# A change to a kernel

A Trainium2 kernel in raw Bass. Each change is traced through the code before it is run; then its result is given, and at the end why.

## The inputs

From the reference program:

~~~python
kernel_name = 'mk_decoder_preln_d1_seqx_r8_9a05ab'
~~~

The reference program's inputs, by name, type and shape:

~~~text
x: float32 [4, 256, 256]
ctx_512: float32 [4, 256, 64]
L0_attn_Wq: float32 [256, 1024]
L0_attn_Wk: float32 [256, 2048]
L0_attn_Wv: float32 [256, 2048]
L0_attn_Wb: float32 [256, 16]
L0_attn_Wa: float32 [256, 8]
L0_attn_A_log: float32 [8]
L0_attn_dt_bias: float32 [8]
L0_attn_conv_q_w: float32 [1024, 1, 4]
L0_attn_conv_k_w: float32 [2048, 1, 4]
L0_attn_conv_v_w: float32 [2048, 1, 4]
L0_attn_Wg: float32 [256, 1024]
L0_attn_norm_w: float32 [128]
L0_attn_Wo: float32 [1024, 256]
L0_xattn_Wq: float32 [64, 64]
L0_xattn_Wk: float32 [64, 64]
L0_xattn_gamma_raw: float32 []
L0_ffn_gate_w: float32 [8, 256]
L0_ffn_base_gate_up: float32 [256, 1408]
L0_ffn_base_down: float32 [704, 256]
L0_ffn_expert_gate_up: float32 [8, 256, 1408]
L0_ffn_expert_down: float32 [8, 704, 256]
~~~

## The kernel

This version passes the check below. Parts that the changes do not touch are left out, as marked.

~~~python
from contextlib import ExitStack
import numpy as np
import concourse.bass as bass
from concourse import mybir
F32 = mybir.dt.float32
ALU = mybir.AluOpType
ACT = mybir.ActivationFunctionType
P = 128
BATCH, SEQ, HID = 4, 256, 256
T = BATCH * SEQ
KT_H = HID // P
TT_N = T // P
HEADS, DH = 8, 128
STEPS = 64
CH = SEQ // STEPS
MU = 2 * STEPS
BC = BATCH * CH
NB = 32
BLOCKS = MU // NB
# ... lines 20 to 23 left out
TOPK = int(SEQ * 0.3)
ROUNDS = -(-TOPK // 8)
LN_EXP = "natural_log_exp_and_others"
# ... lines 27 to 50 left out
    out["tiles"] = np.broadcast_to(np.arange(SLOT_TILES), (P, SLOT_TILES))
    out["filled"] = np.broadcast_to(P * np.arange(TT_N), (P, TT_N))
    return {k: v.astype(np.float32) for k, v in out.items()}
MASKS = mask_table()
MASK_AT = {}
# ... lines 56 to 60 left out
def some(v):
    return not isinstance(v, int) or v > 0
class Head:
    def __init__(self, h, par, use):
        self.h, self.par, self.use = h, par, use
def run_heads(step):
    head = lambda h: Head(h, h % 2, h // 2) if 0 <= h < HEADS else None
    for s in range(HEADS + 3):
        step(head(s), head(s - 1), head(s - 2), head(s - 3))
def number(A, B, C, E):
# ... lines 71 to 107 stand in the diff
    return out
ORDER = order_table()
AT_ORDER = list(ORDER)
# ... lines 111 to 113 left out
def attention(nc, ctx, t, dram):
    sb, sem = t["sb"], t["sem"]
    masks, gam, gwT = t["masks"], t["gam"], t["gwT"]
    def mask(name, first=0, rows=P):
        at, n = MASK_AT[name]
        return masks[first:first + rows, at:at + n]
    ident, ones = mask("ident"), mask("ones")
    eps, one = (mask("scal")[:, i:i + 1] for i in (3, 4))
# ... lines 122 to 131 left out
    g_sb = sb("g_sb", [P, HEADS, BC // 2])
# ... lines 133 to 140 left out
    sh = [sb(f"sh{i}", [P, 4, BC]) for i in range(2)]
    kT = [sb(f"kT{i}", [P, BATCH, CH, MU]) for i in range(2)]
    qE = [sb(f"qE{i}", [P, BATCH, CH, STEPS]) for i in range(2)]
    vtok = [sb(f"vtok{i}", [P, BATCH, CH, DH]) for i in range(2)]
    mq = [sb(f"mq{i}", [P, BATCH, CH, STEPS]) for i in range(2)]
    gate = [sb(f"gate{i}", [P, T]) for i in range(2)]
    R = sb("R", [P, BATCH, DH])
    U = R
    S = sb("S", [P, BATCH, DH])
# ... lines 150 to 153 left out
    kend = sb("kend", [P, BATCH, CH - 1, DH])
# ... lines 155 to 158 left out
    minus_beta = sb("minus_beta", [P, BC])
# ... lines 160 to 162 left out
    kq = sb("kq", [P, BC, MU + STEPS])
    kraw, qraw = kq[:, :, 0:MU], kq[:, :, MU:MU + STEPS]
    dx = sb("dx", [P, BC, STEPS])
# ... lines 166 to 172 stand in the diff
    P32 = sb("P32", [P, BC, NB])
    XP = sb("XP", [P, BC, STEPS])
    blk = sb("blk", [P, NB, NB])
# ... lines 176 to 181 stand in the diff
    zt = vraw[:, 512:512 + 384].rearrange("p (i n) -> p i n", i=3)
    flat = [w[:, :, :, :].rearrange("p b c n -> p (b c n)") for w in (kT[1], vtok[1], TT[1])]
    hT, kcT = flat[0][0:CTX, 0:T], flat[0][0:CTX, T:2 * T]
    qcT, ctok = flat[1][0:CTX, 0:T], flat[1][:, T:T + 512]
    wqk, wqkT = flat[1][0:CTX, T + 512:T + 640], flat[1][0:CTX, T + 640:T + 768]
# ... lines 187 to 192 stand in the diff
    t["slots_zeroed"] = slots_zeroed
    xn = kq[:, :, :].rearrange("p m c -> p (m c)")[:, 0:2 * T].rearrange("p (n d) -> p n d", n=TT_N)
# ... lines 195 to 222 left out
    g_done = sem("g_done")
# ... lines 224 to 232 left out
    sh_done = sem("sh_done")
    proj_done = sem("proj_done")
    evac_done = sem("evac_done")
# ... lines 236 to 243 stand in the diff
    norm_mm = sem("norm_mm")
    turn_done = sem("turn_done")
# ... lines 246 to 251 left out
    qe_done = sem("qe_done")
    b_mm = sem("b_mm")
    at_done = sem("at_done")
    qk_used = sem("qk_used")
    kend_done = sem("kend_done")
# ... lines 257 to 260 left out
    p64_done = sem("p64_done")
    tt_done = sem("tt_done")
# ... lines 263 to 265 left out
    inv_step = sem("inv_step")
    inv_done = sem("inv_done")
# ... lines 268 to 273 stand in the diff
    u_done = sem("u_done")
    o_mm = sem("o_mm")
    o_done = sem("o_done")
    s_mm = sem("s_mm")
# ... lines 278 to 282 left out
    acc_done = sem("acc_done")
# ... lines 284 to 288 left out
    raised = {"pe": [o_mm, oss_mm, u_mm], "dve": [acc_done, og_step], "act": [osq_done]}
    def raise_once(eng, who):
# ... lines 291 to 297 stand in the diff
            was, wh, wn = AT_ORDER[at]
            pe.wait_ge(left[was], PER_HEAD[was] * wh + wn + 1 + (1 if was == "out" else 0))
    def item_done(eng, kind, h, n):
        eng.wait_ge(b_mm, ORDER[kind, h, n] + 1)
# ... lines 302 to 304 left out
    def sync_program(sp):
# ... lines 306 to 310 left out
        sp.dma_start(rows[:, 0, :], dram["A_log"].rearrange("(a n) -> a n", a=1).to_broadcast([P, HEADS])).then_inc(small_in, 16)
        sp.dma_start(rows[:, 1, :], dram["dt_bias"].rearrange("(a n) -> a n", a=1).to_broadcast([P, HEADS])).then_inc(small_in, 16)
        for i, (w, j) in enumerate((("cq", 0), ("ck", 0), ("ck", 1), ("cv", 0), ("cv", 1))):
            src = dram[w].rearrange("(j h p) a k -> j p h (a k)", p=P, h=HEADS)[j]
# ... lines 315 to 344 left out
        blocks = a_blocks.rearrange("(p x) -> p x", x=NB * NB)
        solved = inverses.rearrange("(p r k i) -> k p r i", k=2, r=HALF, i=NB)
        back = inverses.rearrange("(n q r i) -> q r n i", n=BC, q=BLOCKS, r=NB)
        def gather(B):
            for u in range(2):
                sp.wait_ge(at_done, 8 * B.h + 4 * u + 4)
                for q in range(BLOCKS):
                    rows_ = slice(q * NB, (q + 1) * NB)
                    sp.dma_start(diag[q][:, 8 * u:8 * u + 8, :], aT[rows_, 2 * u:2 * u + 2, :, rows_].rearrange("p b c n -> p (b c) n")).then_inc(a_out, 16)
# ... lines 354 to 374 stand in the diff
                sp.wait_ge(at_done, 8 * HEADS)
                sp.wait_ge(qk_used, 8 * HEADS)
                sp.wait_ge(qe_done, 2 * HEADS)
# ... lines 378 to 381 left out
            if A:
                if A.h >= 2:
                    sp.wait_ge(b_mm, ORDER["gate", A.h - 2, 1] + 1)
                sp.dma_start(wg[A.par][:, :, :], dram["Wg"].rearrange("(k p) (h n) -> h p k n", p=P, n=DH)[A.h]).then_inc(wg_in[A.par], 16)
            if C:
# ... lines 387 to 394 stand in the diff
        run_heads(step)
    PROJ = [1, 2, 0, 3, 4]
    def context_products(pe, first, end):
        mm = nc.tensor.matmul
        if first == 0:
            pe.wait_ge(ctx_in, 48)
        for i in range(first, end):
            bank = bankC[i % 2]
# ... lines 403 to 421 left out
    def context_copies(act, first, end):
        dst = [hT[:, 0:512], hT[:, 512:T], wqkT, qcT[:, 0:512], qcT[:, 512:T], kcT[:, 0:512], kcT[:, 512:T]] \
            + [simout[:, i * 512:(i + 1) * 512] for i in range(4)]
        for i, d in list(enumerate(dst))[first:end]:
            act.wait_ge(ctx_mm, i + 1)
            rows_, cols = d.shape[0], d.shape[1]
            nc.scalar.activation(d, bankC[i % 2][0:rows_, 0:cols], ACT.Copy).then_inc(ctx_used, 1)
    def tensor_program(pe):
        mm = nc.tensor.matmul
# ... lines 431 to 438 left out
        def gate_logits():
            pe.wait_ge(small_in, 16 * 10)
            pe.wait_ge(xnt_done, 4)
            for n in range(BC // 2):
                for kt in range(KT_H):
                    for i, bc in enumerate((n, n + BC // 2)):
                        last = mm(bankN[i * STEPS:(i + 1) * STEPS, n * 24:(n + 1) * 24], xnT[:, kt, bc * STEPS:(bc + 1) * STEPS], wab[:, kt, :],
                                  start=kt == 0, stop=kt == 1)
# ... lines 447 to 454 stand in the diff
                    out = bankC[i][:, k * 64:(k + 1) * 64]
                    if k < 3:
                        last = mm(out, mask(("cum", "rest", "ones")[k], i * STEPS, STEPS), gf[half_, :], start=True, stop=True)
                    else:
                        for j, m in enumerate(("even", "odd")):
                            last = mm(out, mask(m, i * STEPS, STEPS), beta_sb[half_, j, :, :].rearrange("p h n -> p (h n)"),
                                      start=j == 0, stop=j == 1)
            last.then_inc(scal_mm, 1)
        def proj(A, p):
# ... lines 464 to 470 left out
            for kt in range(KT_H):
                last = mm(bankA[p % 2][:, :], wbuf[A.par][:, kt, wblk, :], xnT[:, kt, (p % 2) * 512:(p % 2 + 1) * 512],
                          start=kt == 0, stop=kt == 1)
            last.then_inc(proj_done, 1)
        def gates(B, i, bank):
            if i == 0:
                pe.wait_ge(wg_in[B.par], 16 * (B.use + 1))
# ... lines 478 to 488 stand in the diff
                pe.wait_ge(osums_turned, A.h - 2)
            elif i == 0 and A.h:
                pe.wait_ge(sums_done, 6 * A.h)
            elif i == 0:
                pe.wait_ge(sp_step, 1)
            if i == 4:
                pe.wait_ge(sums_done, 6 * A.h + 4)
            at = i % 4 * P
            for q in range(4):
                last = mm(bankN[32 * q:32 * q + 32, at:at + P], ones[:, 0:32],
                          sq[i % 2].rearrange("p (c t) -> p c t", t=P)[:, :, 32 * q:32 * q + 32], start=True, stop=True)
            last.then_inc(norm_mm, 1)
# ... lines 501 to 509 stand in the diff
            if kind == "out":
                out_proj(X, n, bank).then_inc(b_mm, 1)
                return
            if kind in ("pair", "vtok", "kend"):
                b = n
                if b == 0 and kind != "kend":
                    pe.wait_ge(silu_done, 10 * h + {"pair": 6, "vtok": 10}[kind])
                if kind == "kend":
                    pe.wait_ge(kt_copied, 4 * h + 4)
                for c in range(2 if kind == "pair" else CH):
# ... lines 520 to 524 left out
                    else:
                        at = (b * CH + c) * MU
                        last = nc.tensor.transpose(out, vraw[:, at:at + MU], ident)
                last.then_inc(b_mm, 1)
                return
            if kind == "p32":
# ... lines 531 to 536 stand in the diff
            elif kind == "p64":
                pe.wait_ge(x32_done, 2 * h + n + 1)
            else:
                pe.wait_ge(p64_done, 2 * h + n + 1)
            for k in range(BC // 2):
# ... lines 542 to 544 left out
                if kind == "p32":
                    for g in range(2):
                        src, out = slice(2 * g * NB, (2 * g + 1) * NB), slice((2 * g + 1) * NB, (2 * g + 2) * NB)
                        last = mm(bank[out, k * NB:(k + 1) * NB], a_m[src, out], X1[src, m, :], start=True, stop=True)
                elif kind == "t32":
                    for g in range(2):
                        src, out = slice((2 * g + 1) * NB, (2 * g + 2) * NB), slice(2 * g * NB, (2 * g + 1) * NB)
# ... lines 552 to 618 left out
        def out_proj(E, n, bank):
# ... lines 620 to 622 left out
            for k in range(2):
                tile = 2 * n + k
                last = mm(bank[:, k * HID:(k + 1) * HID], og[:, tile * P:(tile + 1) * P], wo[E.par][:, :], start=True, stop=True)
            return last
# ... lines 627 to 633 stand in the diff
            fill(FIRST)
            if E:
                out_sums(E)
            s = number(A, B, C, E)
# ... lines 638 to 644 stand in the diff
                    context_products(pe, slot, slot + 1)
                if s == HEADS + 1 and 2 <= slot < 2 + TT_N:
                    mix_turn(slot - 2)
                if A and 6 <= slot < 10:
                    norm(A, slot - 6)
                if s == 0 and slot == 0:
                    gate_logits()
                if A and slot < 10:
# ... lines 653 to 659 stand in the diff
        a = nc.scalar.activation
# ... lines 661 to 669 left out
        a(rstd[:, :], lnv[:, :], ACT.Exp, scale=-0.5).then_inc(rstd_done, 1)
        for n in range(4):
            act.wait_ge(xnt_mm, n + 1)
            a(xnT[:, :, 2 * n * P:(2 * n + 2) * P].rearrange("p k (m c) -> p m k c", m=2),
              (bankB + [bankN])[n][:, :].rearrange("p (m k c) -> p m k c", m=2, k=2), ACT.Copy).then_inc(xnt_done, 1)
        n1, n2 = BC // 2 * HEADS, BC // 2 * HEADS * 2
        def gate_values():
            act.wait_ge(z_mm, 1)
            act.wait_ge(small_in, 160)
            a(zs[:, :, :], bankN[:, 0:BC // 2 * 24].rearrange("p (n c) -> p n c", c=24), ACT.Copy).then_inc(sp_step, 1)
            act.wait_ge(sp_step, 3)
            a(zt[:, 1, 0:n1], zt[:, 1, 0:n1], ACT.Exp).then_inc(sp_step, 1)
            act.wait_ge(sp_step, 4)
            a(zt[:, 1, 0:n1], zt[:, 1, 0:n1], ACT.Ln, bias=one).then_inc(sp_step, 1)
            a(eA[:, :], rows[:, 0, :], ACT.Exp).then_inc(sp_step, 1)
            a(zt[:, 2, 0:n2].rearrange("p (n c) -> p n c", c=16), zs[:, :, 0:16], ACT.Exp, scale=-1.0).then_inc(sp_step, 1)
# ... lines 686 to 695 stand in the diff
                act.wait_ge(silu_done, 10 * A.h + p - 1)
# ... lines 697 to 699 left out
            a(y[p % 2][:, :, :].rearrange("p b t -> p (b t)"), bankA[p % 2][:, :], ACT.Copy,
              scale=cwh[A.par][:, cb, 3:4]).then_inc(evac_done, 1)
        def silu(A, p):
# ... lines 703 to 713 left out
            src, chunks, j = y[half][:, :, :].rearrange("p b t -> p (b t)"), slice(half * 8, half * 8 + 8), (0, 1, 0, 0, 1)[p // 2]
# ... lines 715 to 720 left out
            if p // 2 <= 2:
                src = src.rearrange("p (m t) -> p m t", t=STEPS)
            a(out, src, ACT.Silu).then_inc(silu_done, 1)
        def gates(B, i, bank):
# ... lines 725 to 740 stand in the diff
            if i == 0 and (not isinstance(A.h, int) or A.h >= 2):
                act.wait_ge(oss_mm, A.h - 1)
            act.wait_ge(silu_done, 10 * A.h + (4 if i < 4 else 6))
            src = kraw[:, 4 * i:4 * i + 4, :] if i < 4 else qraw[:, (i - 4) * 8:(i - 3) * 8, :]
            a(sq[i % 2].rearrange("p (m c) -> p m c", m=4 if i < 4 else 8), src, ACT.Square).then_inc(sq_done, 1)
# ... lines 746 to 750 left out
        def sigmoids():
            act.wait_ge(simb_in, 16)
            act.wait_ge(at_done, 8 * HEADS)
# ... lines 754 to 757 left out
            a(t["am"], t["simb"], ACT.Sigmoid, scale=1.0 / 16).then_inc(sig_done, 1)
            act.wait_ge(gam_done, 3)
            act.wait_ge(sig_done, 1)
            a(t["am"], t["am"], ACT.Copy, scale=gam[:, 2:3]).then_inc(sig_done, 1)
        def keep_k(B):
            for b in range(BATCH):
                if b == 0:
                    act.wait_ge(silu_done, 10 * B.h + 4)
                if b == 0 and (not isinstance(B.h, int) or B.h >= 2):
                    act.wait_ge(ks_mm, 3 * (B.h - 1))
# ... lines 768 to 779 stand in the diff
                return
            if kind == "vtok":
# ... lines 782 to 804 left out
            else:
                a(tt[0:64, ms, 64:128], full[0:64, :, :], ACT.Copy).then_inc(tt_done, 1)
        def scan(C, slot):
            c, ph = slot // 3, slot % 3
            if ph == 2:
                act.wait_ge(o_mm, 4 * C.h + c + 2)
# ... lines 811 to 815 left out
                a(oT[:, :, c * STEPS:(c + 1) * STEPS], bankC[1][:, 0:BATCH * STEPS].rearrange("p (b t) -> p b t", b=BATCH),
                  ACT.Copy).then_inc(o_done, 1)
# ... lines 818 to 839 stand in the diff
                    sigmoids()
                if A and 2 <= slot:
                    silu(A, slot - 2)
                if A and 5 <= slot <= 10:
# ... lines 844 to 852 stand in the diff
        raise_once(dve, "dve")
# ... lines 854 to 861 left out
        for n in range(TT_N):
            v.tensor_scalar(xn[:, n, :], acc[:, n, :], mv[:, n, 0:1], rstd[:, n:n + 1], ALU.subtract, ALU.mult).then_inc(xn_done, 1)
# ... lines 864 to 886 left out
        def conv(A, p, taps):
            cb = PROJ[p // 2]
            src = bankA[p % 2][:, :].rearrange("p (b t) -> p b t", b=2)
# ... lines 890 to 896 left out
        def topk(n, first, end):
            w = simw[n % 2][:, :]
            for k in range(first, end):
                if k == 0:
                    dve.wait_ge(sim_in[n % 2], 16 * (n // 2 + 1))
                if some(2 * ROUNDS * n + k):
                    dve.wait_ge(topk_step, 2 * ROUNDS * n + k)
                if k == 2 * ROUNDS - 1:
                    at = (TOPK - 1) % 8
                    ins = v.tensor_copy(thr[:, n:n + 1], m8[:, at:at + 1])
                elif k % 2 == 0:
                    ins = v.max(out=m8[:, :], in_=w)
                else:
                    ins = v.match_replace(out=w, in_to_replace=m8[:, :], in_values=w, imm_value=-3.0e38)
                ins.then_inc(topk_step, 1)
        def norm_sum(A, i):
# ... lines 913 to 925 left out
            else:
# ... lines 927 to 933 stand in the diff
            v.reciprocal(beta_n[:, :], ksum[:, :]).then_inc(beta_step, 1)
            dve.wait_ge(beta_step, 3 * A.h + 1)
            v.scalar_tensor_tensor(out=minus_beta[:, :], in0=beta_n[:, :], scalar=-1.0, in1=scal[:, :, 3, :][:, A.h, :], op0=ALU.mult,
                                   op1=ALU.mult).then_inc(beta_step, 1)
# ... lines 938 to 972 stand in the diff
            for g in range(2):
                rows_ = slice(2 * g * NB, (2 * g + 1) * NB)
                v.transpose(X1[rows_, :, :], tt[rows_, :, rows_]).then_inc(x1_done, 1)
        def scan(C, slot):
            c, ph = slot // 3, slot % 3
            h, par = C.h, C.par
            if ph == 0 and c > 0:
                if some(3 * h + c):
                    dve.wait_ge(ks_mm, 3 * h + c)
                for b in range(BATCH):
                    v.scalar_tensor_tensor(out=R[:, b, :], in0=bankC[0][:, b * P:(b + 1) * P],
                                           scalar=sh[par][:, 0, b * CH + c:b * CH + c + 1], in1=vtok[par][:, b, c, :],
                                           op0=ALU.mult, op1=ALU.add).then_inc(r_done, 1)
# ... lines 986 to 1019 left out
        def out_rms(E):
# ... lines 1021 to 1024 left out
            v.scalar_tensor_tensor(out=factor[:, :], in0=turned[:, 0:2 * P].rearrange("p (n r) -> p n r", r=32)[:, :, 0], scalar=1.0 / DH, in1=qn[:, E.h, :],
                                   op0=ALU.mult, op1=ALU.add).then_inc(osums_done, 1)
        def out_add(E, n, bank):
            if n == 0:
                dve.wait_ge(factor_done, E.h + 1)
            for k in range(2):
                tile = 2 * n + k
                last = v.scalar_tensor_tensor(out=acc[:, tile, :], in0=bank[:, k * HID:(k + 1) * HID],
                                              scalar=factor[:, tile:tile + 1], in1=acc[:, tile, :], op0=ALU.mult, op1=ALU.add)
            last.then_inc(acc_done, 1)
# ... lines 1035 to 1041 stand in the diff
            fill(FIRST)
            if E:
                out_rms(E)
            s, tiles = number(A, B, C, E), tiles_of(number(A, B, C, E))
            for slot in range(12):
# ... lines 1047 to 1053 left out
                    scan(C, slot)
                if A and 1 <= slot <= 10:
# ... lines 1056 to 1062 stand in the diff
                    gamma_parts()
                    topk(tiles[1], 0, 2 * ROUNDS)
# ... lines 1065 to 1070 left out
                if A and slot == 10:
                    norm_sum(A, 0)
# ... lines 1073 to 1079 stand in the diff
                out_gate(C)
        run_heads(step)
    def gpsimd_program(pool):
# ... lines 1083 to 1086 left out
        def start(A):
            h = A.h
            if not isinstance(h, int) or h >= 2:
                if some(30 * (h - 1)):
# ... lines 1091 to 1103 stand in the diff
                pool.wait_ge(vtok_done, 4 * A.h)
            g.tensor_tensor(kn[:, :], ksum[:, :], half.to_broadcast([P, BC]), ALU.pow).then_inc(kn_done, 1)
# ... lines 1106 to 1124 stand in the diff
                pool.wait_ge(r_done, 12 * (h - 1))
                pool.wait_ge(u_done, 4 * (h - 1))
                pool.wait_ge(s_done, 12 * (h - 1))
            g.tensor_copy(sh[A.par][:, 0:3, :].rearrange("p a k -> p (a k)"),
                          scal[:, :, 0:3, :].rearrange("p h a k -> p h (a k)")[:, h, :])
            g.tensor_copy(sh[A.par][:, 3, :], beta_n[:, :]).then_inc(sh_done, 1)
        def q_decay(A):
# ... lines 1132 to 1138 stand in the diff
                g.tensor_tensor(qE[A.par][:, 2 * i:2 * i + 2, :, :].rearrange("p b c t -> p (b c) t"), qraw[:, i * 8:(i + 1) * 8, :],
                                ex[:, i * 8:(i + 1) * 8, :], ALU.mult).then_inc(qe_done, 1)
        def clear(B):
            if B.h == 1:
                pool.wait_ge(sim_out, 64)
            elif B.h >= 2:
                pool.wait_ge(u_mm, 4 * (B.h - 1) + 1)
            stale = TT[B.par][:, :, :, 3 * NB:].rearrange("p b c n -> p (b c) n")
            g.memset(stale if B.h >= 2 else TT[B.par][:, :, :, :].rearrange("p b c n -> p (b c n)"), 0.0).then_inc(tt_zero, 1)
        def unit(B):
            n = 3 + 2 * (NB - 1) - 1
            if B.h:
                pool.wait_ge(inv_out, 32 * B.h)
            g.memset(inv[:, :, :], 0.0).then_inc(inv_step, 1)
            pool.wait_ge(inv_step, n * B.h + 1)
            for k in range(2):
                half_ = inv[k * STEPS:(k + 1) * STEPS, :, :]
                g.affine_select(out=half_, in_=half_, pattern=[[-2, HALF], [1, NB]], compare_op=ALU.not_equal, fill=1.0, base=-k,
                                channel_multiplier=0).then_inc(inv_step, 1)
            pool.wait_ge(inv_step, n * B.h + 3)
        def invert(B):
            n = 3 + 2 * (NB - 1) - 1
            pool.wait_ge(blk_in, 32 * (B.h + 1))
            for j in range(NB - 1):
# ... lines 1163 to 1165 left out
                g.tensor_tensor(step_term, inv[:, 0:r, j:j + 1].to_broadcast([P, r, k]), blk[:, j:j + 1, j + 1:].to_broadcast([P, r, k]),
                                ALU.mult).then_inc(inv_step, 1)
# ... lines 1168 to 1178 stand in the diff
                invert(B)
            if A:
                if A.h == 0:
# ... lines 1182 to 1192 stand in the diff
FFH = FF // 2
FT = -(-FF // P)
# ... lines 1195 to 1198 left out
def feed_forward(nc, t, dram):
    sb, sem, acc, thr = t["sb"], t["sem"], t["acc"], t["thr"]
# ... lines 1201 to 1204 left out
    at, _ = MASK_AT["ident"]
    ident = masks[:, at:at + P]
    at, _ = MASK_AT["scal"]
# ... lines 1208 to 1210 left out
    tile_no, filled = (masks[:, MASK_AT[n][0]:MASK_AT[n][0] + MASK_AT[n][1]] for n in ("tiles", "filled"))
# ... lines 1212 to 1226 left out
    slot = sb("f_slot", [P, 2, TT_N], mybir.dt.uint32)
# ... lines 1228 to 1232 left out
    back = [sb(f"f_back{i}", [P, HID]) for i in range(4)]
# ... lines 1234 to 1236 left out
    aT = sb("f_actT", [P, 2, FT, P])
# ... lines 1238 to 1313 left out
        for par in range(2):
# ... lines 1315 to 1329 left out
    def tensor_program(pe):
        mm = nc.tensor.matmul
# ... lines 1332 to 1350 left out
        def gate_up(job, xt, e, part):
            for c in (2 * part, 2 * part + 1):
                at = (c % 2) * FF + (c // 2) * FFH
# ... lines 1354 to 1367 left out
        def turn_job(job, par, e, products, turn=None):
# ... lines 1369 to 1398 left out
        first = base(0, 0)
# ... lines 1400 to 1456 left out
        def copy_t(job, par, turn=None):
# ... lines 1458 to 1468 left out
        def turn_job(job, par, turn=None):
# ... lines 1470 to 1659 left out
        t["sem"] = lambda name: ctx.enter_context(nc.semaphore(name))
# ... lines 1661 to 1668 left out
            t["sb"] = lambda name, shape, dt=F32: first.enter_context(nc.sbuf_tensor(name, shape, dt))
            one = attention(nc, first, t, dram)
        t["sb"] = keep
        two = feed_forward(nc, t, dram)
# ... lines 1673 to 1699 left out
def kernel(**inputs):
# ... lines 1701 to 1706 left out
    for short, name in NAMES.items():
# ... lines 1708 to 1711 left out
        dram[short] = nc.dram_tensor(f"in_{short}", a.shape, _mybir.dt.from_np(a.dtype), kind="ExternalInput").ap()
    table = _np.concatenate([MASKS[k] for k in MASKS], axis=1)
    arrays["in_masks"] = table
    dram["masks"] = nc.dram_tensor("in_masks", table.shape, F32, kind="ExternalInput").ap()
    dram["sim"] = nc.dram_tensor("similarities", (TT_N, P, SEQ), F32, kind="Internal").ap()
    dram["slots_x"] = nc.dram_tensor("slots_x", (SLOT_TILES, P, HID), F32, kind="Internal").ap()
    dram["slots_y"] = nc.dram_tensor("slots_y", (JOBS, P, HID), F32, kind="Internal").ap()
    dram["out"] = nc.dram_tensor("out_0", (BATCH, SEQ, HID), F32, kind="ExternalOutput").ap()
# ... lines 1720 to 1722 left out
~~~

## The check

Each version is built for the chip and then run in the instruction-level simulator with its race detector on. The run must end, and the outputs must be finite and agree with the reference within bounds. A version can fail by a data race, a semaphore race, a deadlock, NaN or inf, wrong values, a read of memory that it has not written, or a refusal by the build. The simulator fills memory that was never written with NaN and refuses most reads of bytes that still belong to an earlier tile.

## Change 1, to the kernel above

~~~diff
--- before.py
+++ after.py
@@ -71,37 +71,35 @@
     return A.h if A else B.h + 1 if B else C.h + 2 if C else E.h + 3
 def four(kind):
     return [(kind, b) for b in range(BATCH)]
-FIRST, LAST = "first", "last"
+FIRST, BLOCKS_64, LAST = "first", "blocks of 64", "last"
 FILL = {FIRST: {"B": [("pair", n) for n in range(BC // 2)]},
-        0: {"A": [("dx", 0), ("dx", 1), ("ex", 0), ("ex", 1)]},
         1: {"E": [("out", 0)], "B": [("vtok", 0)]},
         2: {"B": [("vtok", 1)]},
         3: {"B": [("vtok", 2)]},
-        4: {"E": [("out", 1)]},
+        4: {"E": [("out", 1)], "B": [("gate", 0)]},
         5: {"B": [("vtok", 3)]},
         6: {"B": [("kend", 0)]},
         7: {"E": [("out", 2)]},
         8: {"B": [("kend", 1)]},
-        9: {"B": [("gate", 0)]},
+        9: {"B": [("kend", 2), ("gate", 1)]},
         10: {"B": [("p32", 0), ("p32", 1)], "E": [("out", 3)]},
-        11: {"B": [("t32", 0), ("t32", 1), ("kend", 2)]},
-        LAST: {"B": [("x32", 0), ("x32", 1), ("gate", 1), ("p64", 0), ("p64", 1), ("t64", 0), ("t64", 1)]}}
-PLACES = [FIRST] + list(range(12)) + [LAST]
+        11: {"B": [("t32", 0), ("t32", 1)]},
+        BLOCKS_64: {"B": [("x32", 0), ("x32", 1)]},
+        LAST: {"B": [("p64", 0), ("p64", 1), ("t64", 0), ("t64", 1)]}}
+PLACES = [FIRST] + list(range(12)) + [BLOCKS_64, LAST]
 LAG = {"A": 0, "B": 1, "C": 2, "E": 3}
 B_BANKS = 3
-FIRST_DECAYS = 3
-def items_at(place, step):
-    table = FILL[place]
-    if step == 0:
-        table = FILL[0] if place == FIRST_DECAYS else {} if place == 0 else table
-    return table.items()
+SCALARS_AT = 3
+EXP_AT = {0: 7, 1: 2}
+def items_at(place):
+    return FILL.get(place, {}).items()
 def tiles_of(step):
     return [] if step < 2 else [step - 2] if step < HEADS else [HEADS - 2, HEADS - 1] if step == HEADS else []
 def order_table():
     out = {}
     for step in range(HEADS + 3):
         for place in PLACES:
-            for stage, items in items_at(place, step):
+            for stage, items in items_at(place):
                 if 0 <= step - LAG[stage] < HEADS:
                     for kind, n in items:
                         out[kind, step - LAG[stage], n] = len(out)
@@ -166,7 +164,8 @@
     ex = sb("ex", [P, BC, STEPS])
     dm = sb("dm", [P, BC, STEPS])
     y = [sb(f"y{i}", [P, 2, SEQ]) for i in range(2)]
-    gm = sb("gm", [P, BC // 2, STEPS])
+    g_sums = sb("g_sums", [P, 4, HEADS, BC])
+    g_cols, g_rows = g_sums[:, 0, :, :], g_sums[:, 1, :, :].rearrange("p h n -> p (h n)")
     aT = sb("aT", [P, BATCH, CH, MU])
     TT = [sb(f"TT{i}", [P, BATCH, CH, MU]) for i in range(2)]
     X1 = sb("X1", [P, BC, NB])
@@ -176,6 +175,7 @@
     inv = sb("inv", [P, HALF, NB])
     term = sb("term", [P, 136])
     a_blocks = nc.dram_tensor("a_blocks", (BC * BLOCKS * NB * NB,), F32, kind="Internal").ap()
+    sums = nc.dram_tensor("sums", (HEADS * BC * STEPS,), F32, kind="Internal").ap()
     inverses = nc.dram_tensor("inverses", (BC * BLOCKS * NB * NB,), F32, kind="Internal").ap()
     bankA, bankB, bankN, bankC = t["banks"][0:2], t["banks"][2:5], t["banks"][5], t["banks"][6:8]
     zs = vraw[:, 0:BC // 2 * 24].rearrange("p (n c) -> p n c", c=24)
@@ -187,6 +187,7 @@
     simout = flat[2]
     simw = [sb(f"simw{i}", [P, SEQ]) for i in range(2)]
     m8 = sb("m8", [P, 8])
+    dr = sb("dr", [P, BC, STEPS])
     thr = t["thr"]
     zero = oT[:, 0, :]
     zero_done, slots_zeroed = sem("zero_done"), sem("slots_zeroed")
@@ -236,8 +237,13 @@
     conv_step = sem("conv_step")
     silu_done = sem("silu_done")
     gate_done = sem("gate_done")
-    gm_done = sem("gm_done")
-    dx_done = sem("dx_done")
+    rows_done = sem("rows_done")
+    rows_out = sem("rows_out")
+    cols_done = sem("cols_done")
+    dr_in = sem("dr_in")
+    ex_in = sem("ex_in")
+    dr_step = sem("dr_step")
+    fold_done = sem("fold_done")
     ex_done = sem("ex_done")
     dm_done = sem("dm_done")
     sq_done = sem("sq_done")
@@ -268,6 +274,7 @@
     inv_out = sem("inv_out")
     x1_done = sem("x1_done")
     tt_in = sem("tt_in")
+    tt_odd = sem("tt_odd")
     ks_mm = sem("ks_mm")
     r_done = sem("r_done")
     u_mm = sem("u_mm")
@@ -291,7 +298,7 @@
         for n in raised[who]:
             eng.sem_inc(n, 1)
     left = {"pair": qk_used, "kend": kend_done, "vtok": vtok_done, "p32": p32_done, "t32": t32_done, "x32": x32_done,
-            "p64": p64_done, "t64": tt_done, "dx": dx_done, "ex": ex_done, "out": acc_done, "gate": gate_done}
+            "p64": p64_done, "t64": tt_done, "out": acc_done, "gate": gate_done}
     def bank_free(pe, kind, h, n):
         at = ORDER[kind, h, n] - B_BANKS
         if at >= 0:
@@ -354,21 +361,38 @@
             sp.wait_ge(a_out, 32 * BLOCKS * (B.h + 1))
             for k in range(2):
                 sp.dma_start(blk[k * STEPS:(k + 1) * STEPS, :, :].rearrange("p r i -> p (r i)"), blocks).then_inc(blk_in, 16)
+        halves = sums.rearrange("(i p t) -> i p t", i=2, t=STEPS)
+        def rows_to(A_h, out, done):
+            for i in range(2):
+                src = halves[i][A_h * BC // 2:(A_h + 1) * BC // 2, :].rearrange("(a n) t -> a (n t)", a=1)
+                sp.dma_start(out[:, i * BC // 2:(i + 1) * BC // 2, :].rearrange("p n t -> p (n t)"),
+                             src.to_broadcast([P, BC // 2 * STEPS])).then_inc(done, 16)
+        def difference_rows(h):
+            if h:
+                sp.wait_ge(dm_done, h)
+            rows_to(h, dr, dr_in)
+        def decay_rows(h):
+            if h:
+                sp.wait_ge(qe_done, 2 * h)
+            rows_to(h, ex, ex_in)
         def scatter(B):
             sp.wait_ge(inv_done, B.h + 1)
             for k in range(2):
                 sp.dma_start(solved[k], inv[k * STEPS:(k + 1) * STEPS, :, :]).then_inc(inv_out, 16)
             sp.wait_ge(inv_out, 32 * (B.h + 1))
             sp.wait_ge(tt_zero, B.h + 1)
-            for q in range(BLOCKS):
+            for q in (0, 2, 1, 3):
                 rows_ = slice(q * NB, (q + 1) * NB)
-                sp.dma_start(TT[B.par][rows_, :, :, rows_].rearrange("p b c n -> p (b c) n"), back[q]).then_inc(tt_in, 16)
+                sp.dma_start(TT[B.par][rows_, :, :, rows_].rearrange("p b c n -> p (b c) n"),
+                             back[q]).then_inc(tt_odd if q % 2 else tt_in, 16)
         def step(A, B, C, E):
+            s = number(A, B, C, E)
             if B:
                 gather(B)
+            if s == 1:
+                decay_rows(1)
             if A and A.h < HEADS - 1:
                 loads(A.h + 1)
-            s = number(A, B, C, E)
             if 2 <= s <= HEADS:
                 tile_in(s - 1)
             if s == HEADS:
@@ -387,8 +411,19 @@
                 if C.h >= 2:
                     sp.wait_ge(b_mm, ORDER["out", C.h - 2, 3] + 1)
                 sp.dma_start(wo[C.par][:, :], dram["Wo"].rearrange("(h p) n -> h p n", p=P)[C.h]).then_inc(wo_in[C.par], 16)
+            if s == 0:
+                sp.wait_ge(rows_done, 2)
+                for i in range(2):
+                    sp.dma_start(halves[i], g_rows[0:HEADS * BC // 2, i * STEPS:(i + 1) * STEPS]).then_inc(rows_out, 16)
+                sp.wait_ge(rows_out, 32)
+                difference_rows(0)
+                decay_rows(0)
+            if A and A.h < HEADS - 1:
+                difference_rows(A.h + 1)
             if B:
                 scatter(B)
+            if A and 1 <= A.h < HEADS - 1:
+                decay_rows(A.h + 1)
             if s == 1:
                 tiles_out()
                 tile_in(0)
@@ -447,8 +482,12 @@
             last.then_inc(z_mm, 1)
         def scalar_products():
             pe.wait_ge(g_done, 1)
+            gf = g_sb[:, :, :].rearrange("p h n -> p (h n)")
+            for i in range(2):
+                half_ = slice(i * STEPS, (i + 1) * STEPS)
+                mm(bankC[i][0:HEADS * BC // 2, 256:256 + STEPS], gf[half_, :],
+                          mask("upto", i * STEPS, STEPS), start=True, stop=True)
             pe.wait_ge(beta_done, 1)
-            gf = g_sb[:, :, :].rearrange("p h n -> p (h n)")
             for k in range(4):
                 for i in range(2):
                     half_ = slice(i * STEPS, (i + 1) * STEPS)
@@ -478,11 +517,6 @@
             for kt in range(KT_H):
                 last = mm(bank[:, :], wg[B.par][:, kt, :], xnT[:, kt, i * 512:(i + 1) * 512], start=kt == 0, stop=kt == 1)
             return last
-        def decays(A, kind, i, bank):
-            pe.wait_ge(gm_done, A.h + 1)
-            half_ = slice(i * STEPS, (i + 1) * STEPS)
-            return mm(bank[:, :], mask("rest" if kind == "dx" else "ones", i * STEPS, STEPS),
-                      gm[half_, :, :].rearrange("p n t -> p (n t)"), start=True, stop=True)
         def norm(A, i):
             pe.wait_ge(sq_done, 6 * A.h + i + 1)
             if i == 0 and A.h >= 3:
@@ -501,9 +535,6 @@
         def item(kind, n, X):
             h, par, bank = X.h, X.par, bankB[bank_of(kind, X.h, n)]
             bank_free(pe, kind, h, n)
-            if kind in ("dx", "ex"):
-                decays(X, kind, n, bank).then_inc(b_mm, 1)
-                return
             if kind == "gate":
                 gates(X, n, bank).then_inc(b_mm, 1)
                 return
@@ -531,6 +562,8 @@
                 pe.wait_ge(at_done, 8 * h + 4 * n + 4)
                 pe.wait_ge(x1_done, 2 * h + 2)
             elif kind == "t32":
+                if n == 0:
+                    pe.wait_ge(tt_odd, 8 * BLOCKS * (h + 1))
                 pe.wait_ge(p32_done, 2 * h + n + 1)
             elif kind == "x32":
                 pe.wait_ge(t32_done, 2 * h + n + 1)
@@ -627,7 +660,7 @@
         def step(A, B, C, E):
             stages = {"A": A, "B": B, "C": C, "E": E}
             def fill(place):
-                for stage, items in items_at(place, number(A, B, C, E)):
+                for stage, items in items_at(place):
                     if stages[stage]:
                         for kind, n in items:
                             item(kind, n, stages[stage])
@@ -638,7 +671,7 @@
             for slot in range(12):
                 if C:
                     scan(C, slot)
-                if s == 0 and slot == FIRST_DECAYS:
+                if s == 0 and slot == SCALARS_AT:
                     scalar_products()
                 fill(slot)
                 if s == 1 and slot < 11:
@@ -653,7 +686,9 @@
                     proj(A, slot)
                 if A and slot == 11:
                     norm(A, 4)
-                    norm(A, 5)
+            fill(BLOCKS_64)
+            if A:
+                norm(A, 5)
             fill(LAST)
         run_heads(step)
     def scalar_program(act):
@@ -686,10 +721,14 @@
         def scalar_values():
             act.wait_ge(scal_mm, 1)
             for i in range(2):
+                a(g_rows[0:HEADS * BC // 2, i * STEPS:(i + 1) * STEPS], bankC[i][0:HEADS * BC // 2, 256:256 + STEPS],
+                  ACT.Copy).then_inc(rows_done, 1)
+            for i in range(2):
                 v = bankC[i][:, 0:256].rearrange("p (i h n) -> p i h n", i=4, h=HEADS)
                 ns = slice(i * BC // 2, (i + 1) * BC // 2)
                 a(scal[:, :, 0:3, ns].rearrange("p h i n -> p i h n"), v[:, 0:3, :, :], ACT.Exp).then_inc(scal_done, 1)
                 a(scal[:, :, 3, ns], v[:, 3, :, :], ACT.Copy).then_inc(scal_done, 1)
+                a(g_cols[:, :, ns], v[:, 0, :, :], ACT.Copy).then_inc(cols_done, 1)
         def evac(A, p):
             act.wait_ge(proj_done, K_PROJ * A.h + p + 1)
             if some(10 * A.h + p - 1):
@@ -725,16 +764,15 @@
             if B.h >= 2:
                 act.wait_ge(og_step, B.h)
             a(gate[B.par][:, i * 512:(i + 1) * 512], bank[:, :], ACT.Silu).then_inc(gate_done, 1)
-        def decays(A, kind, i, bank):
-            if kind == "dx" and i == 0:
-                nc.scalar.preload_act_table_set(LN_EXP)
-                if A.h:
-                    act.wait_ge(at_done, 8 * A.h)
-                    act.wait_ge(dm_done, 2 * A.h)
-            if kind == "ex" and i == 0 and A.h:
-                act.wait_ge(qe_done, 2 * A.h)
-            a((dx if kind == "dx" else ex)[:, i * 8:(i + 1) * 8, :].rearrange("p n t -> p (n t)"), bank[:, :],
-              ACT.Exp).then_inc(dx_done if kind == "dx" else ex_done, 1)
+        def decays(A):
+            nc.scalar.preload_act_table_set(LN_EXP)
+            act.wait_ge(ex_in, 32 * (A.h + 1))
+            a(ex[:, :, :], ex[:, :, :], ACT.Exp).then_inc(ex_done, 1)
+        def pair_decays(A):
+            act.wait_ge(dr_step, 2 * A.h + 2)
+            if A.h:
+                act.wait_ge(qk_used, 8 * A.h)
+            a(dm[:, :, :], dr[:, :, :], ACT.Exp).then_inc(dm_done, 1)
         def square(A, i):
             if i >= 2:
                 act.wait_ge(norm_mm, 6 * A.h + i - 1)
@@ -768,12 +806,19 @@
                     item_done(act, "kend", B.h - 2, 2)
                 a(kT[B.par][:, b, :, :], kraw[:, b * CH:(b + 1) * CH, :], ACT.Copy).then_inc(kt_copied, 1)
         def item(kind, n, B):
-            if kind not in ("vtok", "p32", "t32", "x32", "p64", "t64", "dx", "ex", "gate"):
+            if kind not in ("vtok", "p32", "t32", "x32", "p64", "t64", "kend", "gate"):
                 return
             item_done(act, kind, B.h, n)
             bank = bankB[bank_of(kind, B.h, n)]
-            if kind in ("dx", "ex"):
-                decays(B, kind, n, bank)
+            if kind == "kend":
+                if n == 0:
+                    act.wait_ge(sh_done, B.h + 1)
+                if B.h:
+                    act.wait_ge(s_mm, 3 * (B.h - 1) + n + 1)
+                for b in range(BATCH):
+                    at = b * CH + n
+                    last = a(kend[:, b, n, :], bank[:, b * P:(b + 1) * P], ACT.Copy, scale=sh[B.par][:, 1, at:at + 1])
+                last.then_inc(kend_done, 1)
                 return
             if kind == "gate":
                 gates(B, n, bank)
@@ -818,22 +863,29 @@
         def step(A, B, C, E):
             stages = {"A": A, "B": B, "C": C, "E": E}
             def fill(place):
-                for stage, items in items_at(place, number(A, B, C, E)):
+                for stage, items in items_at(place):
                     if stages[stage]:
                         for kind, n in items:
                             item(kind, n, stages[stage])
+            s = number(A, B, C, E)
             fill(FIRST)
+            if A and s not in EXP_AT:
+                decays(A)
             if B:
                 keep_k(B)
-            s = number(A, B, C, E)
             for slot in range(12):
+                if A and s not in EXP_AT and slot == 0:
+                    pair_decays(A)
                 if C:
                     scan(C, slot)
                 if s == 0 and slot == 0:
                     gate_values()
                 fill(slot)
-                if s == 0 and slot == FIRST_DECAYS:
+                if s == 0 and slot == SCALARS_AT:
                     scalar_values()
+                if slot == EXP_AT.get(s, -1):
+                    decays(A)
+                    pair_decays(A)
                 if s == 1 and slot < 11:
                     context_copies(act, slot, slot + 1)
                 if s == HEADS and slot == 7:
@@ -844,9 +896,10 @@
                     square(A, slot - 5)
                 if A and slot < 10:
                     evac(A, slot)
-            fill(LAST)
+            fill(BLOCKS_64)
             if C:
                 out_square(C, A.h if A else HEADS - 1)
+            fill(LAST)
         run_heads(step)
     def vector_program(dve):
         v = nc.vector
@@ -927,7 +980,7 @@
                 v.tensor_scalar(qn[:, A.h, :], got, 1e-24, DH * EPS, ALU.max, ALU.mult).then_inc(sums_done, 2)
         def fold_beta(A):
             if some(A.h):
-                dve.wait_ge(dm_done, 2 * A.h)
+                dve.wait_ge(fold_done, A.h)
                 dve.wait_ge(sh_done, A.h)
             dve.wait_ge(sums_done, 6 * A.h + 4)
             dve.wait_ge(scal_done, 5)
@@ -938,35 +991,25 @@
             dve.wait_ge(beta_step, 3 * A.h + 2)
             v.tensor_tensor(beta_n[:, :], beta_n[:, :], scal[:, :, 3, :][:, A.h, :], ALU.mult).then_inc(beta_step, 1)
         def item(kind, n, B):
-            b = n
-            if kind not in ("pair", "kend", "out"):
+            if kind not in ("pair", "out"):
                 return
             item_done(dve, kind, B.h, n)
             bank = bankB[bank_of(kind, B.h, n)][:, :]
             if kind == "out":
                 out_add(B, n, bank)
                 return
-            if kind == "pair":
-                b, cs = n // 2, slice(n % 2 * 2, n % 2 * 2 + 2)
-                both = bank[:, 0:2 * (MU + STEPS)].rearrange("p (c x) -> p c x", c=2)
-                if n == 0:
-                    dve.wait_ge(dm_done, 2 * B.h + 2)
-                v.tensor_tensor(aT[:, b, cs, :].rearrange("p c (t j) -> p c t j", j=2), both[:, :, 0:MU].rearrange("p c (t j) -> p c t j", j=2),
-                                dx[:, 2 * n:2 * n + 2, :].rearrange("p c (n a) -> p c n a", a=1).to_broadcast([P, 2, STEPS, 2]),
-                                ALU.mult).then_inc(at_done, 1)
-                if n == 0 and B.h >= 2:
-                    dve.wait_ge(o_mm, 4 * (B.h - 1) + 1)
-                v.tensor_tensor(mq[B.par][:, b, cs, :], both[:, :, MU:MU + STEPS], dm[:, 2 * n:2 * n + 2, :], ALU.mult).then_inc(qk_used, 1)
-            else:
-                if n == 0:
-                    dve.wait_ge(sh_done, B.h + 1)
-                if B.h:
-                    dve.wait_ge(s_mm, 3 * (B.h - 1) + n + 1)
-                v.tensor_tensor(kend[:, :, n, :], bank.rearrange("p (b n) -> p b n", b=BATCH),
-                                sh[B.par][:, 1, :].rearrange("p (b c a) -> p b c a", b=BATCH, a=1)[:, :, n, :].to_broadcast([P, BATCH, DH]),
-                                ALU.mult).then_inc(kend_done, 1)
+            b, cs = n // 2, slice(n % 2 * 2, n % 2 * 2 + 2)
+            both = bank[:, 0:2 * (MU + STEPS)].rearrange("p (c x) -> p c x", c=2)
+            if n == 0:
+                dve.wait_ge(fold_done, B.h + 1)
+            v.tensor_tensor(aT[:, b, cs, :].rearrange("p c (t j) -> p c t j", j=2), both[:, :, 0:MU].rearrange("p c (t j) -> p c t j", j=2),
+                            dx[:, 2 * n:2 * n + 2, :].rearrange("p c (n a) -> p c n a", a=1).to_broadcast([P, 2, STEPS, 2]),
+                            ALU.mult).then_inc(at_done, 1)
+            if n == 0 and B.h >= 2:
+                dve.wait_ge(o_mm, 4 * (B.h - 1) + 1)
+            v.tensor_tensor(mq[B.par][:, b, cs, :], both[:, :, MU:MU + STEPS], dm[:, 2 * n:2 * n + 2, :], ALU.mult).then_inc(qk_used, 1)
         def turn_blocks(B):
-            dve.wait_ge(tt_in, 16 * BLOCKS * (B.h + 1))
+            dve.wait_ge(tt_in, 8 * BLOCKS * (B.h + 1))
             if B.h:
                 item_done(dve, "p32", B.h - 1, 1)
             tt = TT[B.par][:, :, :, :].rearrange("p b c n -> p (b c) n")
@@ -1035,7 +1078,7 @@
         def step(A, B, C, E):
             stages = {"A": A, "B": B, "C": C, "E": E}
             def fill(place):
-                for stage, items in items_at(place, number(A, B, C, E)):
+                for stage, items in items_at(place):
                     if stages[stage]:
                         for kind, n in items:
                             item(kind, n, stages[stage])
@@ -1056,7 +1099,9 @@
                     conv(A, slot - 1, (2, 3))
                 fill(slot)
                 if tiles and slot == 0:
-                    topk(tiles[0], 0, 8)
+                    topk(tiles[0], 0, 5 if A else 8)
+                if A and tiles and slot == 2:
+                    topk(tiles[0], 5, 9)
                 if not A and tiles and slot == 5:
                     topk(tiles[0], 8, 2 * ROUNDS)
                 if not A and tiles and slot == 9:
@@ -1073,7 +1118,7 @@
                     fold_beta(A)
                 if A and slot == 11:
                     if tiles:
-                        topk(tiles[0], 8, 2 * ROUNDS)
+                        topk(tiles[0], 9, 2 * ROUNDS)
                     norm_sum(A, 1)
             fill(LAST)
             if C:
@@ -1091,13 +1136,6 @@
                     pool.wait_ge(conv_step, 30 * (h - 1))
             g.tensor_copy(cwh[A.par][:, :, :].rearrange("p a k -> p (a k)"),
                           cw[:, :, :, :].rearrange("p h a k -> p h (a k)")[:, h, :]).then_inc(cwh_done, 1)
-            if some(4 * h):
-                item_done(pool, "ex", h - 1, 1)
-            if h == 0:
-                pool.wait_ge(g_done, 1)
-            g.tensor_tensor(gm[:, :, :], g_sb[:, h, :].rearrange("p (n a) -> p n a", a=1).to_broadcast([P, BC // 2, STEPS]),
-                            mask("upto").rearrange("p (a n) -> p a n", a=1).to_broadcast([P, BC // 2, STEPS]),
-                            ALU.mult).then_inc(gm_done, 1)
         def norm(A):
             pool.wait_ge(sums_done, 6 * A.h + 4)
             if some(4 * A.h):
@@ -1106,19 +1144,23 @@
         def out_rms(E):
             pool.wait_ge(osums_done, E.h + 1)
             g.tensor_tensor(factor[:, :], factor[:, :], minus_half.to_broadcast([P, TT_N]), ALU.pow).then_inc(factor_done, 1)
-        def decays(A):
-            h = A.h
-            pool.wait_ge(dx_done, 2 * h + 2)
-            if some(4 * h):
-                pool.wait_ge(qk_used, 8 * h)
-            g.tensor_tensor(dm[:, :, :], dx[:, :, :], mask("seen").rearrange("p (a n) -> p a n", a=1).to_broadcast([P, BC, STEPS]),
-                            ALU.mult).then_inc(dm_done, 1)
+        def differences(h):
+            pool.wait_ge(dr_in, 32 * (h + 1))
+            if h == 0:
+                pool.wait_ge(cols_done, 2)
+            g.tensor_tensor(dr[:, :, :], dr[:, :, :], g_cols[:, h, :].rearrange("p (n a) -> p n a", a=1).to_broadcast([P, BC, STEPS]),
+                            ALU.subtract).then_inc(dr_step, 1)
+            pool.wait_ge(dr_step, 2 * h + 1)
+            g.affine_select(out=dr[:, :, :], in_=dr[:, :, :], pattern=[[0, BC], [2, STEPS]], compare_op=ALU.is_ge, fill=-1000.0, base=1,
+                            channel_multiplier=-1).then_inc(dr_step, 1)
         def fold_beta(A):
             h = A.h
-            pool.wait_ge(dm_done, 2 * h + 1)
+            pool.wait_ge(dm_done, h + 1)
             pool.wait_ge(beta_step, 3 * h + 3)
-            g.tensor_tensor(dx[:, :, :], dx[:, :, :], minus_beta[:, :].rearrange("p (n a) -> p n a", a=1).to_broadcast([P, BC, STEPS]),
-                            ALU.mult).then_inc(dm_done, 1)
+            if h:
+                pool.wait_ge(at_done, 8 * h)
+            g.tensor_tensor(dx[:, :, :], dm[:, :, :], minus_beta[:, :].rearrange("p (n a) -> p n a", a=1).to_broadcast([P, BC, STEPS]),
+                            ALU.mult).then_inc(fold_done, 1)
         def scalars(A):
             h = A.h
             if not isinstance(h, int) or h >= 2:
@@ -1132,7 +1174,7 @@
             for i in range(2):
                 pool.wait_ge(silu_done, 10 * A.h + 5 + i)
                 if i == 0:
-                    pool.wait_ge(ex_done, 2 * A.h + 2)
+                    pool.wait_ge(ex_done, A.h + 1)
                     if not isinstance(A.h, int) or A.h >= 2:
                         if some(4 * (A.h - 1)):
                             pool.wait_ge(o_mm, 4 * (A.h - 1) + 1)
@@ -1168,11 +1210,15 @@
                 pool.wait_ge(inv_step, n * B.h + 2 * j + 4)
                 g.tensor_tensor(inv[:, 0:r, j + 1:], inv[:, 0:r, j + 1:], step_term, ALU.add).then_inc(inv_done if j == NB - 2 else inv_step, 1)
         def step(A, B, C, E):
-            if B:
+            if B and B.h:
                 clear(B)
                 unit(B)
             if A:
                 start(A)
+            if A and A.h == 0:
+                clear(A)
+                unit(A)
+                differences(0)
             if E:
                 out_rms(E)
             if B:
@@ -1182,11 +1228,12 @@
                     pool.wait_ge(scal_done, 4)
                     g.tensor_scalar(scal[:, :, 0, :], scal[:, :, 0, :], -1.0, None, ALU.mult).then_inc(scal_done, 1)
                     pool.wait_ge(scal_done, 5)
-                decays(A)
                 fold_beta(A)
                 norm(A)
                 scalars(A)
                 q_decay(A)
+                if A.h < HEADS - 1:
+                    differences(A.h + 1)
         run_heads(step)
     return {"sync": sync_program, "pe": tensor_program, "act": scalar_program, "dve": vector_program, "pool": gpsimd_program}
 FF = 704
~~~

### Trace

1. Hunks in order.
 - FILL/PLACES: dx and ex items go; `gate` 0/1 move to places 4 and 9, `kend` 2 to 9, x32 to a new place BLOCKS_64.
 - Buffers: `gm` (2 KiB a partition) goes; `g_sums` (2 KiB), `dr` (4 KiB) and DRAM `sums` come.
 - Semaphores: rows_done, rows_out, cols_done, dr_in, ex_in, dr_step, fold_done, tt_odd replace gm_done, dx_done.
 - Sync: row broadcasts into `dr` and `ex`; scatter splits its counts.
 - PE: cumulative rows into bankC columns 256:320; t32 waits tt_odd; norm 5 moves.
 - ACT: rows and columns copied, Exp on `ex` and `dr`, kend evacuation, out_square before LAST.
 - DVE: kend leaves, waits renamed, top-k split.
 - Pool: `differences`, new fold_beta, early clear/unit of head 0.

2. Are the values the same? The old dx was exp(rest · (g · upto)), the sum of g over t < s <= t'. Now `g_rows` holds gfᵀ · upto, the cumulative sum at t', in row h*8+n, and `g_cols` holds the "cum" product at partition p. The subtraction gives cum(t') − cum(p//2), the same sum on the natural reading of the mask names. The select keeps 1 − p + 2t' >= 0: p=0 keeps t'>=0; p=5 keeps t'>=2; p=127 keeps t'=63 only. That is t' >= p//2. Elsewhere −1000 becomes 0 after Exp. `unit` uses the same instruction with `not_equal`, fill 1.0, to build a diagonal, so fill goes where the test fails. The old ex was exp(ones · gm), the cumulative row on all partitions; the broadcast row then Exp equals it.

3. dx is now masked too, through `dm`. Does aT lose something used? Off-diagonal p32 reads take src block before out block, so t' > t there; inside a diagonal block entries with mu' > mu have t' >= t. All are kept.

4. Shapes. `sums` has 8*16*64 = 8192 words, halves [2][64][64]. Head 0 takes rows 0:8, head 3 rows 24:32, head 7 rows 56:64; 512 words fill `out[:, 0:8]` and `out[:, 8:16]`. The new matmuls have K=64, M=64, N=64, ending at column 320 of 512, one bank each. Later `start=True` products in that bank clear bits, not data, as the Trainium skill's PSUM page states, and the new columns never accumulate. scal_mm sits on the last matmul; the tensor engine page has MATMULs complete in order, so ACT's wait covers the new columns.

5. `dr` chain. Head 0: rows_done 2, rows_out 32, dr_in 32, cols_done 2, dr_step 1, 2, dm_done 1. Head 1: sync waits dm_done 1, dr_in 64, dr_step 3, 4, and ACT waits 2*1+2=4. Head 7: dm_done 7, dr_in 256, dr_step 16. Each refill follows ACT's read, which itself followed the Pool writes. The DMA page wants full increments before landed data is trusted: 32 per head is both DMAs, and the next pair cannot start before Pool consumed the first.

6. `ex` chain. decay_rows(0) in step 0, (1) in step 1, (2..7) by `1 <= A.h < HEADS - 1`: eight calls. It waits qe_done 2h, ACT waits ex_in 32(h+1), Pool waits ex_done h+1. Counts agree.

7. `dm` and `dx`. ACT overwrites dm after qk_used 8h. Does that cover Pool's read of dm? DVE's pair 0 of head h−1 waited fold_done h, so yes. Pool writes dx after at_done 8h; DVE reads after fold_done h+1, which carries dm_done to it as well. minus_beta is rewritten after fold_done A.h.

8. Can sync stall in a ring? Step 1: gather(0) needs at_done 4, 8 from DVE's FIRST pairs, which need fold_done 1 from step 0. decay_rows(1) needs qe_done 2 from step 0. difference_rows(2) needs dm_done 2, made by ACT at slot 2 after qk_used 8, dr_step 4 and ex_in 64, all already issued. Then scatter(0). Step 4: difference_rows(5) needs dm_done 5 at ACT slot 0, whose dr_step 10 came from Pool's tail of step 3; scatter(3) needs inv_done; decay_rows(5) needs q_decay(4), behind nothing later on sync. In step 0 Pool blocks on dr_in, fed by ACT slot 3, ahead of the Pool work of slot 10. Step 7 issues no new rows and Pool skips `differences`. No ring closes.

9. kend on ACT. Does the read of `sh` race with Pool's later rewrite? Pool waits s_done 12(h−1), which follows the state matmuls of head h−2. These consume kend; the exact PE wait is in left-out lines, but the same semaphore kend_done is still raised three times a head. The overwrite of kend[n] waits s_mm 3(h−1)+n+1. For n=2 at slot 9, scan c=2 covers slots 6 to 8 and scan precedes fill, so the producer is not later on ACT. `scale` is a [P,1] SBUF pointer with a PSUM input, legal.

10. tt_in now gets q=0,2: 32 = 8*4 per head; tt_odd gets q=1,3: 32. turn_blocks reads blocks 2g only; p32 uses aT and X1; t32 reads the odd ones after tt_odd. Next-head increments need at_done of the next head, behind both waits on DVE and PE.

11. Tail. ACT x32 precedes out_square; PE x32 precedes norm 5, which needs sq_done 6h+6 from slot 10. Any norm_mm wait in out_square is fed before LAST. Top-k with A runs 0–5, 5–9, 9–end; without A 0–8, 8–end: contiguous.

12. Head 0's clear and unit in step 0 touch TT[0] and inv. The printed aliases are kT[1], vtok[1], TT[1], so TT[0] is free; tt_zero and inv_step counts are unchanged. Net SBUF growth is 4 KiB, and the total cannot be formed.

13. Exp in scalar_values now has no preload directly before it; the activation page says a compiler pass places the needed load.

14. Nothing found breaks. The riskiest new access is the DMA refill of `dr` under ACT and Pool; `sp.wait_ge(dm_done, h)` closes it. Remaining doubt is SBUF space and left-out waits around bankC and kend. The forecast is a pass.

Verdict before the run: it passes the check (chance of passing: 80 in 100).

### Result

The version passed the check. It also gave the right result on a Trainium2 chip.

## Why change 1 passed

A near version failed with a data race:

~~~text
PsumBankConflict: PSUM bank conflict (core 0): PE WRITE(bank6) and the earlier PE WRITE(bank6) both use PSUM bank 6, partitions 0-31, and nothing orders them: the earlier instruction is PE instruction #55 and engine PE is only synchronized with PE instructions through #50. PSUM collision: two Tensor Engine matmuls from different row tiles (stationary operands at SBUF partitions 0 and 64, tiling mode 64x64) write the same PSUM bank quadrant (partitions 0-63 and 0-63) without ordering. The PE array runs different row tiles of one tiling mode concurrently; on trn2 this is NRT error 1004 (PSUM_COLLISION) at 4 or more fp32 columns per matmul and silently wrong sums at 1-2 columns.
[cut]
~~~

From that version to this one:

~~~diff
--- before.py
+++ after.py
@@ -238,5 +238,4 @@
     silu_done = sem("silu_done")
     gate_done = sem("gate_done")
-    rows_mm = sem("rows_mm")
     rows_done = sem("rows_done")
     rows_out = sem("rows_out")
@@ -414,5 +413,5 @@
                 sp.dma_start(wo[C.par][:, :], dram["Wo"].rearrange("(h p) n -> h p n", p=P)[C.h]).then_inc(wo_in[C.par], 16)
             if s == 0:
-                sp.wait_ge(rows_done, 1)
+                sp.wait_ge(rows_done, 2)
                 for i in range(2):
                     sp.dma_start(halves[i], g_rows[0:HEADS * BC // 2, i * STEPS:(i + 1) * STEPS]).then_inc(rows_out, 16)
@@ -487,7 +486,6 @@
             for i in range(2):
                 half_ = slice(i * STEPS, (i + 1) * STEPS)
-                last = mm(bankC[0][0:HEADS * BC // 2, 256 + i * STEPS:256 + (i + 1) * STEPS], gf[half_, :],
+                mm(bankC[i][0:HEADS * BC // 2, 256:256 + STEPS], gf[half_, :],
                           mask("upto", i * STEPS, STEPS), start=True, stop=True)
-            last.then_inc(rows_mm, 1)
             pe.wait_ge(beta_done, 1)
             for k in range(4):
@@ -722,7 +720,8 @@
             a(zt[:, 2, 0:n2].rearrange("p (n c) -> p n c", c=16), zs[:, :, 0:16], ACT.Exp, scale=-1.0).then_inc(sp_step, 1)
         def scalar_values():
-            act.wait_ge(rows_mm, 1)
-            a(g_rows[0:HEADS * BC // 2, :], bankC[0][0:HEADS * BC // 2, 256:256 + 2 * STEPS], ACT.Copy).then_inc(rows_done, 1)
             act.wait_ge(scal_mm, 1)
+            for i in range(2):
+                a(g_rows[0:HEADS * BC // 2, i * STEPS:(i + 1) * STEPS], bankC[i][0:HEADS * BC // 2, 256:256 + STEPS],
+                  ACT.Copy).then_inc(rows_done, 1)
             for i in range(2):
                 v = bankC[i][:, 0:256].rearrange("p (i h n) -> p i h n", i=4, h=HEADS)
~~~

The place most easily broken is the pair of new row-sum matmuls in `scalar_products`. Their stationary operand is `gf[half_, :]`, at partitions 0 to 63 for i=0 and 64 to 127 for i=1. They are therefore in different row tiles, and no wait stands between them. What keeps them apart is the destination, `bankC[i][0:HEADS * BC // 2, 256:256 + STEPS]`: the half at partition 0 writes bank 6 and the half at 64 writes bank 7. The later `cum`, `rest`, `ones`, `even` and `odd` products also pair half i with `bankC[i]`.

The near version wrote both halves to `bankC[0]`, at columns 256 and 320. The message names this: stationary operands at partitions 0 and 64, mode 64x64, both on bank 6, unordered. Disjoint columns do not help. The rule is in the message and in the Trainium skill's PSUM page: different row tiles may not write one bank and quadrant at the same time.

The near copy also waited only on `rows_mm`, while PE could go on writing bank 6. That second overlap is likely but not named by the message. Here the copies wait on `scal_mm`, raised by the last product, before they read either bank.

The trace in hindsight. The forecast was right. Step 4 came closest to the deciding place: K=64, M=64, N=64, ending at column 320, with `scal_mm` covering ACT's read. It tested only `has_written`, bank size and completion order. It never asked whether the two halves, at partitions 0 and 64, run as concurrent row tiles on one bank, so the main risk stayed unexamined. Step 14 named the `dr` refill as the riskiest access instead. Steps 9, 12 and 14 left doubts: PE's wait before reading kend, SBUF space, and the waits around bankC. The build settles space, the race check settles the waits in the simulator, and the chip run gave right values. Step 9 leaned on left-out PE lines.

To carry over. When small matmuls with K=64 are added in pairs over partition halves, check that the halves at partitions 0 and 64 write different PSUM banks or quadrants, or are ordered. Disjoint columns and in-order completion do not make one bank safe for two row tiles.
